# A change to a kernel

A Trainium2 kernel in Tile for eight cores. Each change is traced through the code before it is run; then its result is given, and at the end why.

## The inputs

From the reference program:

~~~python
kernel_name = 'mk_flamingo_gated_d1_seqx_r8_45d129'
~~~

The reference program's inputs, by name, type and shape, before any split over the cores:

~~~text
x: bfloat16 [2, 256, 256]
ctx_512: bfloat16 [2, 512, 64]
g_xattn: bfloat16 [1]
g_ffn: bfloat16 [1]
L0_xattn_Wq: bfloat16 [2048, 256]
L0_xattn_w_kc_q: bfloat16 [16, 128, 192]
L0_xattn_w_kc_kv: bfloat16 [16, 128, 64]
L0_xattn_W_qr: bfloat16 [16, 192, 64]
L0_xattn_W_kr: bfloat16 [16, 64, 64]
L0_xattn_Wo: bfloat16 [256, 2048]
L0_ffn_gate_w: bfloat16 [64, 256]
L0_ffn_gu_w: bfloat16 [64, 128, 256]
L0_ffn_dp_w: bfloat16 [64, 256, 64]
L0_ffn_sh_gate_w: bfloat16 [64, 256]
L0_ffn_sh_up_w: bfloat16 [64, 256]
L0_ffn_sh_down_w: bfloat16 [256, 64]
L0_ffn_sh_gate1_w: bfloat16 [1, 256]
~~~

## The kernel

This version passes the check below.

~~~python
import numpy as np
from concourse import mybir
from concourse.masks import make_identity
AF = mybir.ActivationFunctionType
ALU = mybir.AluOpType
AX = mybir.AxisListType
BF = mybir.dt.bfloat16
F32 = mybir.dt.float32
ALL = ("core_a", "core_b", "hbm")
def input_shard_spec():
    return {
        "x": ("core_a", ("core_b", "hbm"), None),
        "ctx_512": ("core_a", None, None),
        "L0_xattn_Wq": (ALL, None),
        "L0_xattn_w_kc_q": (ALL, None, None),
        "L0_xattn_w_kc_kv": (ALL, None, None),
        "L0_xattn_W_qr": (ALL, None, None),
        "L0_xattn_W_kr": (ALL, None, None),
        "L0_xattn_Wo": (None, ALL),
        "L0_ffn_gu_w": (ALL, None, None),
        "L0_ffn_dp_w": (ALL, None, None),
    }
def rope_table():
    d = np.arange(0, 64, 2, dtype=np.float32)
    inv = 1.0 / 10000.0 ** (d / 64)
    t = np.arange(512, dtype=np.float32)
    fr = t[:, None] * inv[None, :].astype(np.float32)
    sin, cos = np.sin(fr), np.cos(fr)
    sin[:, :16] *= -1.0
    tab = np.stack([cos.reshape(128, 4, 32), sin.reshape(128, 4, 32)], axis=1)
    return np.ascontiguousarray(tab.astype(np.float32)).reshape(128, 256)
ENG = mybir.EngineType
def kernel(tc, ins, outs):
    nc = tc.nc
    tab_d = nc.inline_tensor(rope_table(), name="rope_tab")
    with tc.sbuf_pool(name="sb", bufs=1) as sb, tc.psum_pool(name="ps", bufs=1) as ps:
        with tc.manual_schedule(engines={ENG.PE, ENG.DVE, ENG.Activation, ENG.Pool, ENG.SP}):
            body(tc, nc, ins, outs[0], tab_d, sb, ps)
def body(tc, nc, ins, out, tab_d, sb, ps):
    V, A, G, T = nc.vector, nc.scalar, nc.gpsimd, nc.tensor
    mm = T.matmul
    def S(shape, dt, name):
        return sb.tile(shape, dt, name=name)
    cnt = [0]
    def P(bank, shape=(128, 512), dt=F32):
        cnt[0] += 1
        return ps.tile(list(shape), dt, tag=f"b{bank}", bufs=1, name=f"p{bank}_{cnt[0]}")
    x_own = S([64, 260], BF, "x_own")
    ctx = S([128, 4, 64], BF, "ctx")
    tab = S([128, 2, 4, 32], F32, "tab")
    wq = S([128, 2, 256], BF, "wq")
    wkq = S([128, 2, 192], BF, "wkq")
    wkv = S([128, 2, 64], BF, "wkv")
    wqr = S([96, 2, 2, 64], BF, "wqr")
    wkr = S([64, 2, 64], BF, "wkr")
    wo = S([128, 2, 256], BF, "wo")
    s1 = S([128, 256], BF, "s1")
    s2 = S([65, 256], BF, "s2")
    shd = S([128, 2, 64], BF, "shd")
    guw = S([128, 8, 256], BF, "guw")
    dpw = S([128, 2, 8, 64], BF, "dpw")
    gx = S([128, 2], BF, "gx")
    D1, D2 = nc.sync.dma_start, nc.scalar.dma_start
    A.preload_act_table_set("natural_log_exp_and_others")
    D1(out=x_own[:, 0:256], in_=ins["x"][0])
    D2(out=wqr[:], in_=ins["L0_xattn_W_qr"][:].rearrange("h (c p) r -> p h c r", c=2))
    D1(out=wkr[:], in_=ins["L0_xattn_W_kr"][:].rearrange("h d r -> d h r"))
    D2(out=wkq[:], in_=ins["L0_xattn_w_kc_q"][:].rearrange("h k q -> k h q"))
    D1(out=wq[:], in_=ins["L0_xattn_Wq"][:].rearrange("(h k) d -> k h d", h=2))
    D2(out=ctx[:], in_=ins["ctx_512"][0].rearrange("(p j) d -> p j d", j=4))
    D1(out=tab[:].rearrange("p a j d -> p (a j d)"), in_=tab_d[:])
    D1(out=wo[:], in_=ins["L0_xattn_Wo"][:].rearrange("(c n) k -> n c k", c=2))
    D1(out=gx[:, 0:1], in_=ins["g_xattn"][:].unsqueeze(0).to_broadcast([128, 1]))
    D1(out=gx[:, 1:2], in_=ins["g_ffn"][:].unsqueeze(0).to_broadcast([128, 1]))
    for k in range(2):
        D1(out=guw[:, 4 * k:4 * k + 4], in_=ins["L0_ffn_gu_w"][4 * k:4 * k + 4].rearrange("e i d -> i e d"))
    D1(out=wkv[:], in_=ins["L0_xattn_w_kc_kv"][:].rearrange("h k d -> k h d"))
    D1(out=s1[0:64, :], in_=ins["L0_ffn_gate_w"][:])
    D1(out=s1[64:128, :], in_=ins["L0_ffn_sh_gate_w"][:])
    D1(out=s2[0:64, :], in_=ins["L0_ffn_sh_up_w"][:])
    D1(out=s2[64:65, :], in_=ins["L0_ffn_sh_gate1_w"][:])
    D1(out=shd[:], in_=ins["L0_ffn_sh_down_w"][:].rearrange("(c p) i -> p c i", c=2))
    for c in range(2):
        D1(out=dpw[:, c], in_=ins["L0_ffn_dp_w"][:, 128 * c:128 * c + 128, :].rearrange("e p i -> p e i"))
    ident = S([128, 128], BF, "ident")
    ident2 = S([128, 64], BF, "ident2")
    ones = S([128, 128], BF, "ones")
    sel = S([128, 4, 128], BF, "sel")
    selt = S([128, 4, 64], BF, "selt")
    i16 = S([128, 16], BF, "i16")
    eps = S([128, 1], F32, "eps")
    wtr = S([128, 8, 64], BF, "wtr")
    q0 = S([128, 8, 64], BF, "q0")
    q1 = S([128, 8, 64], BF, "q1")
    ka0 = S([128, 4, 128], BF, "ka0")
    ka1 = S([128, 4, 128], BF, "ka1")
    kv = S([128, 4, 132], BF, "kv")
    dum = S([128, 512], BF, "dum")
    xnT_all = S([128, 8, 2, 64], BF, "xnT_all")
    o_all = S([128, 8, 260], BF, "o_all")
    xn1T_all = S([128, 8, 2, 64], BF, "xn1T_all")
    rec = S([128, 4, 256], BF, "rec")
    fin_all = S([64, 8, 256], BF, "fin_all")
    V.memset(dum[:], 0.0)
    V.memset(eps[:], 1e-5)
    V.memset(x_own[:, 256:260], 0.0)
    make_identity(nc, ident[:])
    def dummy(n, cols=512, bank=7):
        pd = P(bank)
        for _ in range(n):
            mm(pd[:, 0:cols], dum[:, 0:128], dum[:, 0:cols], start=True, stop=True)
    with tc.collective(
        replica_groups=[list(range(8))],
        shared_outs=[xnT_all[:], o_all[:], xn1T_all[:], rec[:], fin_all[:], q0[0:64], q1[64:128], wtr[0:8]],
        sems=10,
    ) as cc:
        sems = cc.sems
        bc = cc.remote_dma_broadcast_einops
        G.memset(ka0[64:128], 1.0)
        G.memset(ka1[0:64], 1.0)
        G.memset(kv[:, :, 128:129], 1.0)
        G.memset(ones[:], 1.0 / 256)
        G.memset(wtr[:], 0.0)
        dummy(7)
        st = S([64, 6], F32, "st")
        ag = S([64, 2], F32, "ag")
        lv = S([64, 2], F32, "lv")
        V.bn_stats(st[:], x_own[:, 0:256])
        V.bn_aggr(ag[:], st[:])
        A.activation(lv[:, 0:1], ag[:, 1:2], AF.Ln, bias=eps[0:64])
        A.activation(lv[:, 1:2], lv[:, 0:1], AF.Exp, scale=-0.5)
        xc = S([64, 256], BF, "xc")
        V.tensor_scalar(xc[:], x_own[:, 0:256], ag[:, 0:1], None, op0=ALU.subtract)
        dg = S([64, 64], BF, "dg")
        V.tensor_scalar(dg[:], ident[0:64, 0:64], lv[:, 1:2], None, op0=ALU.mult)
        wT = S([64, 512], BF, "wT")
        pw = P(2, (64, 512), BF)
        for h in range(2):
            for c in range(2):
                T.transpose(pw[:, 192 * h + 96 * c:192 * h + 96 * c + 96], wqr[:, h, c, :], ident[0:96, 0:96])
        for h in range(2):
            T.transpose(pw[:, 384 + 64 * h:448 + 64 * h], wkr[:, h, :], ident[0:64, 0:64])
        pt = P(6, (128, 2, 64))
        for c in range(2):
            mm(pt[:, c], xc[:, 128 * c:128 * c + 128], dg[:], start=True, stop=True)
        xT = S([128, 2, 64], BF, "xT")
        A.copy(wT[:], pw[:])
        V.tensor_copy(xT[:], pt[:])
        bc(xnT_all[:], xT[:], remote_sem=sems[0], repeat="R p c t -> S p R c t")
        r1 = S([128, 4, 64], F32, "r1")
        r2 = S([128, 4, 64], F32, "r2")
        def pairs(ap):
            return ap.rearrange("p j (a b) -> p j a b", b=2)
        def dup(ap, n):
            return ap.unsqueeze(3).to_broadcast([128, 4, n, 2])
        G.tensor_tensor(pairs(r1[:]), pairs(ctx[:]), dup(tab[:, 0], 32), op=ALU.mult)
        G.tensor_tensor(i16[:], ident[:, 0:16], ident[:, 16:32], op=ALU.add)
        for k in range(2, 8):
            G.tensor_tensor(i16[:], i16[:], ident[:, 16 * k:16 * k + 16], op=ALU.add)
        G.memset(selt[:], 0.0)
        for t in range(4):
            G.tensor_copy(selt[:, t, 16 * t:16 * t + 16], i16[:])
        t1 = S([96, 2, 2, 256], BF, "t1")
        p1 = [P(0, (96, 2, 256)), P(1, (96, 2, 256))]
        for h in range(2):
            for c in range(2):
                mm(p1[h][:, c], wkq[:, h, 96 * c:96 * c + 96], wq[:, h, :], start=True, stop=True)
        p2 = P(3, (96, 2, 2, 64))
        for h in range(2):
            for c in range(2):
                mm(p2[:, h, c], wT[:, 192 * h + 96 * c:192 * h + 96 * c + 96], wT[:, 384 + 64 * h:448 + 64 * h], start=True, stop=True)
        bcw = S([96, 2, 2, 64], BF, "bcw")
        A.copy(t1[:, 0], p1[0][:])
        V.tensor_copy(t1[:, 1], p1[1][:])
        A.copy(bcw[:], p2[:])
        V.tensor_tensor(pairs(r2[:, :, 0:32]), pairs(ctx[:, :, 32:64]), dup(tab[:, 1, :, 0:16], 16), op=ALU.mult)
        V.tensor_tensor(pairs(r2[:, :, 32:64]), pairs(ctx[:, :, 0:32]), dup(tab[:, 1, :, 16:32], 16), op=ALU.mult)
        p3 = [P(4, (128, 2, 64)), P(5, (128, 2, 64))]
        mh = S([128, 2, 128], BF, "mh")
        for c in range(2):
            for h in range(2):
                for k in range(2):
                    mm(p3[c][:, h], t1[:, h, k, 128 * c:128 * c + 128], bcw[:, h, k, :], start=(k == 0), stop=(k == 1))
        A.copy(mh[:, 0].rearrange("p (h k) -> p h k", h=2), p3[0][:])
        V.tensor_copy(mh[:, 1].rearrange("p (h k) -> p h k", h=2), p3[1][:])
        V.tensor_tensor(kv[:, :, 0:64], r1[:], r2[:], op=ALU.add)
        V.tensor_copy(kv[:, :, 64:128], kv[:, :, 0:64])
        cc.wait_inc(sems[0], 16, acquire=[xnT_all[:]])
        pqs = [P(0, (128, 4, 64)), P(1, (128, 4, 64))]
        for k in range(2):
            for c in range(2):
                mm(pqs[k][:], mh[:, c, :], xnT_all[:, 4 * k:4 * k + 4, c, :], start=(c == 0), stop=(c == 1))
        qs = S([128, 8, 64], BF, "qs")
        V.tensor_copy(qs[:, 0:4], pqs[0][:])
        A.copy(qs[:, 4:8], pqs[1][:])
        bc(q0[0:64], qs[0:64], remote_sem=sems[1], rearrange="R p S t -> S p R t")
        bc(q1[64:128], qs[64:128], remote_sem=sems[2], rearrange="R p S t -> S p R t")
        G.tensor_tensor(ident2[:], ident[:, 0:64], ident[:, 64:128], op=ALU.add)
        pkv = P(2, (128, 4, 128), BF)
        for j in range(4):
            T.transpose(pkv[:, j], kv[:, j, 0:128], ident[:])
        V.tensor_copy(ka0[0:64], pkv[0:64])
        A.copy(ka1[64:128], pkv[64:128])
        ga = S([128, 12], F32, "ga")
        tg = S([128, 2], F32, "tg")
        A.activation(ga[:, 0:2], gx[:], AF.Abs)
        A.activation(ga[:, 2:4], ga[:, 0:2], AF.Exp, scale=-2.0)
        A.activation(ga[:, 4:6], gx[:], AF.Sign)
        A.activation(ga[:, 6:8], ga[:, 2:4], AF.Ln, bias=1.0)
        A.activation(ga[:, 8:10], ga[:, 6:8], AF.Exp, scale=-1.0)
        G.tensor_tensor(ga[:, 10:12], ga[:, 2:4], ga[:, 4:6], op=ALU.mult)
        G.tensor_tensor(ga[:, 10:12], ga[:, 4:6], ga[:, 10:12], op=ALU.subtract)
        G.tensor_tensor(tg[:], ga[:, 10:12], ga[:, 8:10], op=ALU.mult)
        po = P(3, (128, 2, 2, 128), BF)
        pm = P(6, (128, 2))
        for h in range(2):
            for c in range(2):
                T.transpose(po[:, h, c], wo[:, c, 128 * h:128 * h + 128], ident[:])
            for c in range(2):
                mm(pm[:, h:h + 1], wo[:, c, 128 * h:128 * h + 128], ones[:, 0:1], start=(c == 0), stop=(c == 1))
        woT = S([128, 2, 260], BF, "woT")
        wom = S([128, 2], F32, "wom")
        V.tensor_copy(wom[:], pm[:])
        V.tensor_copy(woT[:, :, 256:257], wom[:].unsqueeze(2))
        for h in range(2):
            V.tensor_scalar(woT[:, h, 0:256], po[:, h].rearrange("p c n -> p (c n)"), wom[:, h:h + 1], None, op0=ALU.subtract)
        guT = S([128, 4, 2, 2, 128], BF, "guT")
        dT = S([128, 4, 2, 128], BF, "dT")
        ws = S([128, 2, 193], BF, "ws")
        shdT = S([64, 2, 128], BF, "shdT")
        def prep_gu(p, bank, eng):
            pw = P(bank, (128, 2, 2, 128), BF)
            for e in range(2):
                for c in range(2):
                    T.transpose(pw[:, e, c], guw[:, 2 * p + e, 128 * c:128 * c + 128], ident[:])
            eng(guT[:, p].rearrange("p c g (e i) -> p e (c g) i", e=2), pw[:].rearrange("p e c (g i) -> p e (c g) i", g=2))
        def prep_d(c, bank, eng):
            pw = P(bank, (128, 4, 128), BF)
            for p in range(4):
                T.transpose(pw[:, p], dpw[:, c, 2 * p:2 * p + 2, :].rearrange("p e i -> p (e i)"), ident[:])
            eng(dT[:, :, c, :], pw[:])
        def prep_s(bank, eng):
            pw = P(bank, (128, 1024), BF)
            for c in range(2):
                T.transpose(pw[:, 256 * c:256 * c + 128], s1[:, 128 * c:128 * c + 128], ident[:])
                T.transpose(pw[:, 256 * c + 128:256 * c + 193], s2[:, 128 * c:128 * c + 128], ident[0:65, 0:65])
                T.transpose(pw[0:64, 512 + 128 * c:640 + 128 * c], shd[:, c, :], ident[:])
            eng(ws[:], pw[:, 0:512].rearrange("p (c n) -> p c n", c=2)[:, :, 0:193])
            eng(shdT[:].rearrange("p c n -> p (c n)"), pw[0:64, 512:768])
        prep_gu(0, 5, A.copy)
        cc.wait_inc(sems[1], 16, acquire=[q0[0:64]])
        cc.wait_inc(sems[2], 16, acquire=[q1[64:128]])
        nm = S([128, 8], F32, "nm")
        ctxn = S([128, 4, 2, 64], BF, "ctxn")
        ctxT = S([128, 4, 128], BF, "ctxT")
        ex = S([128, 4, 2, 4, 128], BF, "ex")
        def scores(r):
            pa = P(r % 3)
            mm(pa[64:128], q0[0:64, r, :], ka0[0:64].rearrange("p j l -> p (j l)"), start=True, stop=True)
            mm(pa[0:64], q1[64:128, r, :], ka1[64:128].rearrange("p j l -> p (j l)"), start=True, stop=True)
            V.tensor_reduce(nm[:, r:r + 1], pa[:], axis=AX.X, op=ALU.max, negate=True)
        def diag(g):
            rs = slice(2 * g, 2 * g + 2)
            V.tensor_tensor(q0[64:128, rs], ident2[64:128].unsqueeze(1).to_broadcast([64, 2, 64]),
                            nm[64:128, rs].unsqueeze(2).to_broadcast([64, 2, 64]), op=ALU.mult)
            G.tensor_tensor(q1[0:64, rs], ident2[0:64].unsqueeze(1).to_broadcast([64, 2, 64]),
                            nm[0:64, rs].unsqueeze(2).to_broadcast([64, 2, 64]), op=ALU.mult)
        def expo(g):
            for h, (q, ka) in enumerate(((q0, ka0), (q1, ka1))):
                pb = P(3 + h, (128, 4, 128))
                for j in range(4):
                    mm(pb[:, j], ka[:, j, :], q[:, 2 * g:2 * g + 2, :].rearrange("p r t -> p (r t)"), start=True, stop=True)
                A.activation(ex[:, g, h], pb[:], AF.Exp)
        pcs = {}
        pc5 = []
        def pv(g):
            if g == 0:
                pc5.append(P(5, (128, 3, 2, 65)))
            pc = pc5[0][:, g] if g < 3 else P(0, (128, 2, 65))[:]
            pcs[g] = pc
            for h in range(2):
                for j in range(4):
                    mm(pc[:, h], ex[:, g, h, j, :], kv[:, j, 64:129], start=(j == 0), stop=(j == 3))
        def norm(g):
            pc = pcs[g]
            ri = S([128, 2], F32, f"ri{g}")
            V.reciprocal(ri[:], pc[:, :, 64])
            V.tensor_tensor(ctxn[:, g], pc[:, :, 0:64], ri[:].unsqueeze(2).to_broadcast([128, 2, 64]), op=ALU.mult)
        def oproj(g, bank):
            pct = P(bank, (128, 128), BF)
            T.transpose(pct[:], ctxn[:, g].rearrange("p h d -> p (h d)"), ident[:])
            V.tensor_copy(ctxT[:, g], pct[:])
        def cols(r):
            return ctxT[:, r // 2, 64 * (r % 2):64 * (r % 2) + 64]
        def oproj2(g):
            for r in (2 * g, 2 * g + 1):
                for c in range(2):
                    mm(pxT[:, c], o_all[:, r, 128 * c:128 * c + 128], cols(r), start=False, stop=(r == 7 and c == 1))
        def resid(g):
            for r in (2 * g, 2 * g + 1):
                mm(px[:], cols(r), o_all[:, r, 0:257], start=False, stop=(r == 7))
        scores(0)
        scores(1)
        po2 = P(4, (128, 257))
        for h in range(2):
            mm(po2[64 * h:64 * h + 64, :], wkv[:, h, :], woT[:, h, 0:257], start=True, stop=True)
        osb = S([128, 260], BF, "osb")
        G.memset(osb[:, 256:260], 0.0)
        A.activation(osb[:, 0:257], po2[:], AF.Copy, scale=tg[:, 0:1])
        bc(o_all[:], osb[:], remote_sem=sems[3], repeat="R p f -> S p R f")
        diag(0)
        scores(2)
        prep_s(7, A.copy)
        scores(3)
        prep_gu(1, 6, A.copy)
        scores(4)
        expo(0)
        diag(1)
        pxT = P(7, (128, 2, 64))
        for c in range(2):
            mm(pxT[:, c], xc[:, 128 * c:128 * c + 128], ident[0:64, 0:64], start=(c == 0), stop=False)
        scores(5)
        scores(6)
        expo(1)
        diag(2)
        scores(7)
        pv(0)
        expo(2)
        diag(3)
        pv(1)
        norm(0)
        norm(1)
        cc.wait_inc(sems[3], 16, acquire=[o_all[:]])
        oproj(0, 6)
        oproj(1, 6)
        expo(3)
        px = P(2, (64, 257))
        mm(px[:], ident[0:64, 0:64], x_own[:, 0:257], start=True, stop=False)
        oproj2(0)
        oproj2(1)
        pv(2)
        norm(2)
        oproj(2, 6)
        resid(0)
        oproj2(2)
        pv(3)
        norm(3)
        resid(1)
        oproj(3, 6)
        resid(2)
        oproj2(3)
        G.memset(sel[:], 0.0)
        for p in range(4):
            G.tensor_copy(
                sel[0:8, p, :].rearrange("p (e i) -> p e i", e=2),
                ident[0:8, 2 * p:2 * p + 2].unsqueeze(2).to_broadcast([8, 2, 64]),
            )
        sq = S([128, 2, 64], BF, "sq")
        A.activation(sq[:], pxT[:], AF.Square)
        prep_gu(2, 3, V.tensor_copy)
        pvr = P(5, (128, 64))
        for c in range(2):
            mm(pvr[:], ones[:], sq[:, c], start=(c == 0), stop=(c == 1))
        resid(3)
        lv2 = S([128, 2, 64], F32, "lv2")
        A.activation(lv2[:, 0], pvr[:], AF.Ln, bias=eps[:])
        A.activation(lv2[:, 1], lv2[:, 0], AF.Exp, scale=-0.5)
        xn1T = S([128, 2, 64], BF, "xn1T")
        V.tensor_tensor(xn1T[:], pxT[:], lv2[:, 1].unsqueeze(1).to_broadcast([128, 2, 64]), op=ALU.mult)
        bc(xn1T_all[:], xn1T[:], remote_sem=sems[4], repeat="R p c t -> S p R c t")
        pr = P(5, (64, 193))
        for c in range(2):
            mm(pr[:], xn1T[:, c, :], ws[:, c, :], start=(c == 0), stop=(c == 1))
        nmx = S([64, 1], F32, "nmx")
        V.tensor_reduce(nmx[:], pr[:, 0:64], axis=AX.X, op=ALU.max, negate=True)
        le = S([64, 64], F32, "le")
        A.activation(le[:], pr[:, 0:64], AF.Exp, bias=nmx[:])
        A.preload_act_table_set("silu_and_others")
        t8 = S([64, 8], F32, "t8")
        V.max(t8[:], pr[:, 0:64])
        wu = S([64, 64], F32, "wu")
        wsum = S([64, 2], F32, "wsum")
        V.scalar_tensor_tensor(wu[:], pr[:, 0:64], t8[:, 7:8], le[:], op0=ALU.is_ge, op1=ALU.mult, accum_out=wsum[:, 0:1])
        prep_gu(3, 4, V.tensor_copy)
        V.reciprocal(wsum[:, 1:2], wsum[:, 0:1])
        wn = S([64, 64], BF, "wn")
        V.tensor_scalar(wn[:], wu[:], wsum[:, 1:2], tg[0:64, 1:2], op0=ALU.mult, op1=ALU.mult)
        pwt = P(3, (64, 64), BF)
        T.transpose(pwt[:], wn[:], ident[0:64, 0:64])
        wts = S([64, 64], BF, "wts")
        V.tensor_copy(wts[:], pwt[:])
        bc(wtr[0:8], wts[:], remote_sem=sems[5], rearrange="R (S e) t -> S e R t", sizes={"S": 8})
        xm = S([64, 1], F32, "xm")
        x1 = S([64, 256], F32, "x1")
        V.tensor_copy(xm[:], px[:, 256:257])
        prep_d(0, 0, V.tensor_copy)
        V.tensor_scalar(x1[:], px[:, 0:256], xm[:], None, op0=ALU.add)
        prep_d(1, 1, V.tensor_copy)
        cc.wait_inc(sems[4], 16, acquire=[xn1T_all[:]])
        xv = xn1T_all[:].rearrange("p r c (t i) -> p c t r i", t=4)
        wv = wtr[:].rearrange("p r (t i) -> p t r i", t=4)
        its, iws, sgs, pds = {}, {}, {}, {}
        part = S([128, 4, 256], BF, "part")
        def gate(f, p):
            pg = P(p % 2, (128, 2, 8, 16))
            for c in range(2):
                mm(pg[:], guT[:, p, c, 0, :], xv[:, c, 2 * f:2 * f + 2], start=(c == 0), stop=(c == 1))
            sgs[p] = S([128, 256], BF, f"sg{f}{p}")
            A.activation(sgs[p][:], pg[:].rearrange("p t r i -> p (t r i)"), AF.Silu)
        def up(f, p):
            pu = P(2 + p % 2, (128, 2, 8, 16))
            for c in range(2):
                mm(pu[:], guT[:, p, c, 1, :], xv[:, c, 2 * f:2 * f + 2], start=(c == 0), stop=(c == 1))
            its[p] = S([128, 256], BF, f"it{f}{p}")
            V.tensor_tensor(its[p][:], pu[:].rearrange("p t r i -> p (t r i)"), sgs[p][:], op=ALU.mult)
        def wgt(f, p):
            pwb = P(4, (128, 2, 8, 16))
            mm(pwb[:], sel[:, p, :], wv[:, 2 * f:2 * f + 2], start=True, stop=True)
            wb = S([128, 256], BF, f"wb{f}{p}")
            A.copy(wb[:], pwb[:].rearrange("p t r i -> p (t r i)"))
            iws[p] = S([128, 256], BF, f"iw{f}{p}")
            V.tensor_tensor(iws[p][:], its[p][:], wb[:], op=ALU.mult)
        def down(f, p):
            if p == 0:
                pds[f] = P(6 + f, (128, 2, 256))
            for t in range(2):
                mm(pds[f][:, t], iws[p][:, 128 * t:128 * t + 128], dT[:, p].rearrange("p c n -> p (c n)"),
                   start=(p == 0 and t == 0), stop=(p == 3 and t == 1))
        def send(f):
            V.tensor_copy(part[:, 2 * f:2 * f + 1], pds[f][:, 0:1])
            A.copy(part[:, 2 * f + 1:2 * f + 2], pds[f][:, 1:2])
            bc(rec[:, 2 * f:2 * f + 2], part[:, 2 * f:2 * f + 2], remote_sem=sems[6 + f],
               rearrange="R (S i) t f -> S (R i) t f", sizes={"S": 8})
        gate(0, 0)
        up(0, 0)
        gate(0, 1)
        up(0, 1)
        gate(0, 2)
        up(0, 2)
        cc.wait_inc(sems[5], 16, acquire=[wtr[0:8]])
        wgt(0, 0)
        gate(0, 3)
        up(0, 3)
        wgt(0, 1)
        wgt(0, 2)
        down(0, 0)
        wgt(0, 3)
        down(0, 1)
        gate(1, 0)
        up(1, 0)
        down(0, 2)
        gate(1, 1)
        up(1, 1)
        down(0, 3)
        wgt(1, 0)
        gate(1, 2)
        send(0)
        up(1, 2)
        wgt(1, 1)
        gate(1, 3)
        up(1, 3)
        down(1, 0)
        wgt(1, 2)
        down(1, 1)
        wgt(1, 3)
        shs = S([64, 64], BF, "shs")
        A.activation(shs[:], pr[:, 64:128], AF.Silu)
        sm = S([64, 3], F32, "sm")
        A.activation(sm[:, 0:1], pr[:, 192:193], AF.Tanh, scale=0.5)
        shi = S([64, 64], BF, "shi")
        V.tensor_tensor(shi[:], pr[:, 128:192], shs[:], op=ALU.mult)
        down(1, 2)
        psi = P(0, (64, 64), BF)
        T.transpose(psi[:], shi[:], ident[0:64, 0:64])
        shiT = S([64, 64], BF, "shiT")
        V.tensor_copy(shiT[:], psi[:])
        down(1, 3)
        psh = P(1, (64, 256))
        mm(psh[:], shiT[:], shdT[:].rearrange("p c n -> p (c n)"), start=True, stop=True)
        send(1)
        V.tensor_scalar(sm[:, 1:2], sm[:, 0:1], 0.5, 0.5, op0=ALU.mult, op1=ALU.add)
        V.tensor_scalar(sm[:, 2:3], sm[:, 1:2], tg[0:64, 1:2], None, op0=ALU.mult)
        base = S([64, 256], F32, "base")
        V.scalar_tensor_tensor(base[:], psh[:], sm[:, 2:3], x1[:], op0=ALU.mult, op1=ALU.add)
        fin = S([64, 256], BF, "fin")
        for f in range(2):
            pf = P(2 + f, (64, 256))
            cc.wait_inc(sems[6 + f], 16, acquire=[rec[:, 2 * f:2 * f + 2]])
            rows = slice(32 * f, 32 * f + 32)
            for t in range(2):
                mm(pf[rows], selt[:, 2 * f + t, rows], rec[:, 2 * f + t, :], start=(t == 0), stop=(t == 1))
            V.tensor_tensor(fin[rows], pf[rows], base[rows], op=ALU.add)
            bc(fin_all[rows], fin[rows], remote_sem=sems[8 + f], repeat="R p f -> S p R f")
        for f in range(2):
            cc.wait_inc(sems[8 + f], 16, acquire=[fin_all[32 * f:32 * f + 32]])
    ov = out[:, :, :].rearrange("b (r t) d -> t (b r) d", t=64)
    nc.scalar.dma_start(out=ov[0:32], in_=fin_all[0:32])
    nc.sync.dma_start(out=ov[32:64], in_=fin_all[32:64])
~~~

## The check

Each version is built for the chip and then run in the instruction-level simulator with its race detector on. The run must end, and the outputs must be finite and agree with the reference within bounds. A version can fail by a data race, a semaphore race, a deadlock, NaN or inf, wrong values, a read of memory that it has not written, or a refusal by the build. The simulator fills memory that was never written with NaN and refuses most reads of bytes that still belong to an earlier tile. Tile gives a tile its slot at its first write; tiles of one tag take their slots in the order in which the code first writes them, while other ready work may be reordered; a deadlock over slots is found when the kernel is built. The race detector takes semaphore waits and drains, with what follows from them, as order. Queue order serves between TensorE's matmuls and transposes, except in the row-tile case below; on another engine it does not order a compute instruction's write after an earlier compute instruction's read, whatever the distance. It also counts as data races, when nothing orders them, two engines on one PSUM bank and 32-partition quadrant, reads included; two matmuls from different row tiles of one tiling mode into one bank and quadrant; and two Pool instructions in which different Q7 cores both read or both write the same 16 partitions, the cores being counted from each operand's start partition. A wait on an engine's compute instruction covers its earlier compute instructions. Most reads of SBUF or PSUM bytes last written under another tensor's name are refused, padding included.

## Change 1, to the kernel above

~~~diff
--- before.py
+++ after.py
@@ -310,44 +310,43 @@
         bc(o_all[:], osb[:], remote_sem=sems[3], repeat="R p f -> S p R f")
         diag(0)
         scores(2)
-        prep_s(7, A.copy)
+        prep_gu(1, 6, A.copy)
         scores(3)
-        prep_gu(1, 6, A.copy)
+        diag(1)
         scores(4)
         expo(0)
-        diag(1)
+        scores(5)
+        diag(2)
+        prep_s(7, A.copy)
+        scores(6)
+        expo(1)
         pxT = P(7, (128, 2, 64))
         for c in range(2):
             mm(pxT[:, c], xc[:, 128 * c:128 * c + 128], ident[0:64, 0:64], start=(c == 0), stop=False)
-        scores(5)
-        scores(6)
-        expo(1)
-        diag(2)
         scores(7)
+        diag(3)
         pv(0)
         expo(2)
-        diag(3)
+        norm(0)
         pv(1)
-        norm(0)
         norm(1)
+        expo(3)
+        oproj(0, 2)
+        oproj(1, 2)
+        px = P(6, (64, 257))
+        mm(px[:], ident[0:64, 0:64], x_own[:, 0:257], start=True, stop=False)
         cc.wait_inc(sems[3], 16, acquire=[o_all[:]])
-        oproj(0, 6)
-        oproj(1, 6)
-        expo(3)
-        px = P(2, (64, 257))
-        mm(px[:], ident[0:64, 0:64], x_own[:, 0:257], start=True, stop=False)
+        pv(2)
+        norm(2)
         oproj2(0)
         oproj2(1)
-        pv(2)
-        norm(2)
-        oproj(2, 6)
-        resid(0)
-        oproj2(2)
+        oproj(2, 2)
         pv(3)
         norm(3)
+        oproj2(2)
+        resid(0)
+        oproj(3, 2)
         resid(1)
-        oproj(3, 6)
-        resid(2)
         oproj2(3)
         G.memset(sel[:], 0.0)
         for p in range(4):
@@ -361,16 +360,23 @@
         pvr = P(5, (128, 64))
         for c in range(2):
             mm(pvr[:], ones[:], sq[:, c], start=(c == 0), stop=(c == 1))
-        resid(3)
         lv2 = S([128, 2, 64], F32, "lv2")
         A.activation(lv2[:, 0], pvr[:], AF.Ln, bias=eps[:])
         A.activation(lv2[:, 1], lv2[:, 0], AF.Exp, scale=-0.5)
+        resid(2)
+        resid(3)
+        prep_d(0, 0, V.tensor_copy)
+        prep_d(1, 1, V.tensor_copy)
+        prep_gu(3, 4, A.copy)
         xn1T = S([128, 2, 64], BF, "xn1T")
         V.tensor_tensor(xn1T[:], pxT[:], lv2[:, 1].unsqueeze(1).to_broadcast([128, 2, 64]), op=ALU.mult)
         bc(xn1T_all[:], xn1T[:], remote_sem=sems[4], repeat="R p c t -> S p R c t")
-        pr = P(5, (64, 193))
+        pr = P(7, (64, 193))
         for c in range(2):
             mm(pr[:], xn1T[:, c, :], ws[:, c, :], start=(c == 0), stop=(c == 1))
+        xm = S([64, 1], F32, "xm")
+        x1 = S([64, 256], F32, "x1")
+        V.tensor_copy(xm[:], px[:, 256:257])
         nmx = S([64, 1], F32, "nmx")
         V.tensor_reduce(nmx[:], pr[:, 0:64], axis=AX.X, op=ALU.max, negate=True)
         le = S([64, 64], F32, "le")
@@ -381,21 +387,10 @@
         wu = S([64, 64], F32, "wu")
         wsum = S([64, 2], F32, "wsum")
         V.scalar_tensor_tensor(wu[:], pr[:, 0:64], t8[:, 7:8], le[:], op0=ALU.is_ge, op1=ALU.mult, accum_out=wsum[:, 0:1])
-        prep_gu(3, 4, V.tensor_copy)
         V.reciprocal(wsum[:, 1:2], wsum[:, 0:1])
         wn = S([64, 64], BF, "wn")
         V.tensor_scalar(wn[:], wu[:], wsum[:, 1:2], tg[0:64, 1:2], op0=ALU.mult, op1=ALU.mult)
-        pwt = P(3, (64, 64), BF)
-        T.transpose(pwt[:], wn[:], ident[0:64, 0:64])
-        wts = S([64, 64], BF, "wts")
-        V.tensor_copy(wts[:], pwt[:])
-        bc(wtr[0:8], wts[:], remote_sem=sems[5], rearrange="R (S e) t -> S e R t", sizes={"S": 8})
-        xm = S([64, 1], F32, "xm")
-        x1 = S([64, 256], F32, "x1")
-        V.tensor_copy(xm[:], px[:, 256:257])
-        prep_d(0, 0, V.tensor_copy)
-        V.tensor_scalar(x1[:], px[:, 0:256], xm[:], None, op0=ALU.add)
-        prep_d(1, 1, V.tensor_copy)
+        dummy(4, 512, 5)
         cc.wait_inc(sems[4], 16, acquire=[xn1T_all[:]])
         xv = xn1T_all[:].rearrange("p r c (t i) -> p c t r i", t=4)
         wv = wtr[:].rearrange("p r (t i) -> p t r i", t=4)
@@ -414,7 +409,7 @@
             its[p] = S([128, 256], BF, f"it{f}{p}")
             V.tensor_tensor(its[p][:], pu[:].rearrange("p t r i -> p (t r i)"), sgs[p][:], op=ALU.mult)
         def wgt(f, p):
-            pwb = P(4, (128, 2, 8, 16))
+            pwb = P(4 + p % 2, (128, 2, 8, 16))
             mm(pwb[:], sel[:, p, :], wv[:, 2 * f:2 * f + 2], start=True, stop=True)
             wb = S([128, 256], BF, f"wb{f}{p}")
             A.copy(wb[:], pwb[:].rearrange("p t r i -> p (t r i)"))
@@ -422,23 +417,56 @@
             V.tensor_tensor(iws[p][:], its[p][:], wb[:], op=ALU.mult)
         def down(f, p):
             if p == 0:
-                pds[f] = P(6 + f, (128, 2, 256))
+                if f == 0:
+                    both = P(6, (128, 2, 256))
+                    pds[f] = [both[:, 0], both[:, 1], both]
+                else:
+                    pds[f] = [P(7, (128, 256))[:], P(6, (128, 256))[:]]
             for t in range(2):
-                mm(pds[f][:, t], iws[p][:, 128 * t:128 * t + 128], dT[:, p].rearrange("p c n -> p (c n)"),
-                   start=(p == 0 and t == 0), stop=(p == 3 and t == 1))
+                mm(pds[f][t], iws[p][:, 128 * t:128 * t + 128], dT[:, p].rearrange("p c n -> p (c n)"),
+                   start=(p == 0 and (f == 1 or t == 0)), stop=(p == 3 and (f == 1 or t == 1)))
         def send(f):
-            V.tensor_copy(part[:, 2 * f:2 * f + 1], pds[f][:, 0:1])
-            A.copy(part[:, 2 * f + 1:2 * f + 2], pds[f][:, 1:2])
+            if f == 0:
+                A.copy(part[:, 0:2], pds[0][2][:])
+            else:
+                V.tensor_copy(part[:, 2], pds[1][0])
+                A.copy(part[:, 3], pds[1][1])
             bc(rec[:, 2 * f:2 * f + 2], part[:, 2 * f:2 * f + 2], remote_sem=sems[6 + f],
                rearrange="R (S i) t f -> S (R i) t f", sizes={"S": 8})
+        def combine(f):
+            pf = P(5 - f, (64, 256))
+            cc.wait_inc(sems[6 + f], 16, acquire=[rec[:, 2 * f:2 * f + 2]])
+            rows = slice(32 * f, 32 * f + 32)
+            for t in range(2):
+                mm(pf[rows], selt[:, 2 * f + t, rows], rec[:, 2 * f + t, :], start=(t == 0), stop=(t == 1))
+            V.tensor_tensor(fin[rows], pf[rows], base[rows], op=ALU.add)
+            bc(fin_all[rows], fin[rows], remote_sem=sems[8 + f], repeat="R p f -> S p R f")
         gate(0, 0)
         up(0, 0)
+        pwt = P(5, (64, 64), BF)
+        T.transpose(pwt[:], wn[:], ident[0:64, 0:64])
+        wts = S([64, 64], BF, "wts")
+        V.tensor_copy(wts[:], pwt[:])
+        bc(wtr[0:8], wts[:], remote_sem=sems[5], rearrange="R (S e) t -> S e R t", sizes={"S": 8})
+        shs = S([64, 64], BF, "shs")
+        sm = S([64, 3], F32, "sm")
+        A.activation(shs[:], pr[:, 64:128], AF.Silu)
+        A.activation(sm[:, 0:1], pr[:, 192:193], AF.Tanh, scale=0.5)
+        shi = S([64, 64], BF, "shi")
+        V.tensor_tensor(shi[:], pr[:, 128:192], shs[:], op=ALU.mult)
         gate(0, 1)
         up(0, 1)
+        psi = P(5, (64, 64), BF)
+        T.transpose(psi[:], shi[:], ident[0:64, 0:64])
+        shiT = S([64, 64], BF, "shiT")
+        V.tensor_copy(shiT[:], psi[:])
         gate(0, 2)
         up(0, 2)
         cc.wait_inc(sems[5], 16, acquire=[wtr[0:8]])
         wgt(0, 0)
+        psh = P(7, (64, 256))
+        mm(psh[:], shiT[:], shdT[:].rearrange("p c n -> p (c n)"), start=True, stop=True)
+        V.tensor_scalar(x1[:], px[:, 0:256], xm[:], None, op0=ALU.add)
         gate(0, 3)
         up(0, 3)
         wgt(0, 1)
@@ -446,15 +474,19 @@
         down(0, 0)
         wgt(0, 3)
         down(0, 1)
+        V.tensor_scalar(sm[:, 1:2], sm[:, 0:1], 0.5, 0.5, op0=ALU.mult, op1=ALU.add)
+        V.tensor_scalar(sm[:, 2:3], sm[:, 1:2], tg[0:64, 1:2], None, op0=ALU.mult)
+        base = S([64, 256], F32, "base")
+        V.scalar_tensor_tensor(base[:], psh[:], sm[:, 2:3], x1[:], op0=ALU.mult, op1=ALU.add)
         gate(1, 0)
         up(1, 0)
         down(0, 2)
         gate(1, 1)
         up(1, 1)
         down(0, 3)
+        send(0)
         wgt(1, 0)
         gate(1, 2)
-        send(0)
         up(1, 2)
         wgt(1, 1)
         gate(1, 3)
@@ -463,34 +495,12 @@
         wgt(1, 2)
         down(1, 1)
         wgt(1, 3)
-        shs = S([64, 64], BF, "shs")
-        A.activation(shs[:], pr[:, 64:128], AF.Silu)
-        sm = S([64, 3], F32, "sm")
-        A.activation(sm[:, 0:1], pr[:, 192:193], AF.Tanh, scale=0.5)
-        shi = S([64, 64], BF, "shi")
-        V.tensor_tensor(shi[:], pr[:, 128:192], shs[:], op=ALU.mult)
         down(1, 2)
-        psi = P(0, (64, 64), BF)
-        T.transpose(psi[:], shi[:], ident[0:64, 0:64])
-        shiT = S([64, 64], BF, "shiT")
-        V.tensor_copy(shiT[:], psi[:])
+        fin = S([64, 256], BF, "fin")
+        combine(0)
         down(1, 3)
-        psh = P(1, (64, 256))
-        mm(psh[:], shiT[:], shdT[:].rearrange("p c n -> p (c n)"), start=True, stop=True)
         send(1)
-        V.tensor_scalar(sm[:, 1:2], sm[:, 0:1], 0.5, 0.5, op0=ALU.mult, op1=ALU.add)
-        V.tensor_scalar(sm[:, 2:3], sm[:, 1:2], tg[0:64, 1:2], None, op0=ALU.mult)
-        base = S([64, 256], F32, "base")
-        V.scalar_tensor_tensor(base[:], psh[:], sm[:, 2:3], x1[:], op0=ALU.mult, op1=ALU.add)
-        fin = S([64, 256], BF, "fin")
-        for f in range(2):
-            pf = P(2 + f, (64, 256))
-            cc.wait_inc(sems[6 + f], 16, acquire=[rec[:, 2 * f:2 * f + 2]])
-            rows = slice(32 * f, 32 * f + 32)
-            for t in range(2):
-                mm(pf[rows], selt[:, 2 * f + t, rows], rec[:, 2 * f + t, :], start=(t == 0), stop=(t == 1))
-            V.tensor_tensor(fin[rows], pf[rows], base[rows], op=ALU.add)
-            bc(fin_all[rows], fin[rows], remote_sem=sems[8 + f], repeat="R p f -> S p R f")
+        combine(1)
         for f in range(2):
             cc.wait_inc(sems[8 + f], 16, acquire=[fin_all[32 * f:32 * f + 32]])
     ov = out[:, :, :].rearrange("b (r t) d -> t (b r) d", t=64)
~~~

### Trace

1. Hunks, in order.
 - Attention: `prep_gu(1, 6, ...)`, `prep_s(7, ...)`, `diag`, `norm`, `pv` and the o_all wait move; `oproj` goes from bank 6 to bank 2, `px` from bank 2 to bank 6.
 - Router: `resid(2)`, `resid(3)`, `prep_d` and `prep_gu(3, 4, A.copy)` come earlier; `pr` goes from bank 5 to 7; `xm` comes earlier.
 - `pwt`, `wts` and the sems[5] send move after `up(0, 0)`; `dummy(4, 512, 5)` is new.
 - `wgt` uses banks 4 and 5. `down` uses one tile in bank 6 for f=0 and two tiles, banks 7 and 6, for f=1. `send(0)` is one ScalarE copy.
 - `combine(f)` uses banks 5 and 4. The shared expert (`shs`, `sm`, `shi`, `psi`, `psh`, `x1`, `base`) moves into the gate phase. `combine(0)` precedes `down(1, 3)` and `send(1)`.

2. Slots, banks 0 to 3. Every tag has bufs=1, so each older tile must have its last access before the next tile's first write.
 - Bank 0: scores 0, 3, 6 (each ended by its `tensor_reduce`), `pv(3)` ended by `norm(3)`, `prep_d(0, 0)` ended by its copy, gates 0 and 2.
 - Bank 1: scores 1, 4, 7, `prep_d(1, 1)`, gates 1 and 3.
 - Bank 2: `pkv`, scores 2 and 5, then four `pct` tiles, each ended by `V.tensor_copy(ctxT[:, g], pct[:])`, then `up`. Scores(5) precedes `oproj(0, 2)`.
 - Bank 3: `po`, `expo` h=0, `prep_gu(2, 3)`, `up` with p odd. No old access follows a new first write.

3. Banks 4 to 7, where the reassignments are.
 - Bank 4: `po2`, `expo` h=1 through expo(3), `prep_gu(3, 4)`, wgt p=0 and 2, `combine(1)`.
 - Bank 5: `prep_gu(0)`, `pc5` (last read `norm(2)`), `pvr` (read by the Ln), dummy, `pwt` (read into wts), `psi` (read into shiT), then `wgt(0, 1)`. The last wgt tile is `wgt(1, 3)`, before `combine(0)`.
 - Bank 6: `pm`, `prep_gu(1)`, `px`, `both`, then `pds[1][1]`. Does px outlive its slot? Its last read is `V.tensor_scalar(x1[:], px[:, 0:256], ...)`, after psh and before `gate(0, 3)`; `both` is first written in `down(0, 0)`, later. `both` is read in `send(0)`, before `down(1, 0)`.
 - Bank 7: dummy, `prep_s`, `pxT`, `pr`, `psh`, `pds[1][0]`. pxT's last read is the xn1T multiply, before pr's matmul. pr's last read is shi, before gate(0, 1); psh comes after `wgt(0, 0)`. psh's last read is `base`, before `gate(1, 0)`.
 With program order on all five engines, every slot wait points backward, so no cycle forms.

4. Does pxT in bank 7 meet prep_s? The order is `prep_s(7)`, scores(6), expo(1), `pxT = P(7...)`. Both ScalarE copies of prep_s are ahead of pxT's first matmul, and the slot makes that matmul wait. ws is ready long before pr.

5. Accumulation bits.
 - pxT: c=0 starts and clears the bank, c=1 with start=False overwrites, the oproj2 calls add. No other tile enters bank 7 until pr.
 - px in bank 6 opens with start=True; no bank 6 matmul of another tile comes between it and `resid(3)`, as oproj went to bank 2.
 - `both`: p=0, t=0 starts; the Trainium skill's PSUM page says this clears the whole 2 KiB bank over the written quadrants, so t=1 overwrites. p=1 to 3 add.
 - f=1: `start=(p == 0 and (f == 1 or t == 0))` is true for both t at p=0, which is right for two tiles in two banks.

6. Could two engines meet in one bank? pv(1) now follows norm(0), and both use pc5 in bank 5: TensorE write after VectorE read, in one tile. Tile serializes any same-bank pair of engines within a tensor, so pv(1) waits. pr is read by ScalarE (shs, sm) and VectorE (shi); that is one tile and falls under the same rule. send(1) reads bank 7 on VectorE and bank 6 on ScalarE, which are different banks. send(0) reads bank 6 from ScalarE alone.

7. Row tiles. scores puts rows 0 to 63 into quadrants 2 and 3, and rows 64 to 127 into quadrants 0 and 1, in each bank alike. px, pxT's opener, pwt, psi and psh all contract over partitions 0 to 63. None brings a row-64 operand into a quadrant used by row 0 in its bank. combine and oproj contract over 128.

8. Data before use in the attention part.
 - diag(1) needs nm[2:4], and scores(3) precedes it. diag(2) follows scores(5), diag(3) follows scores(7). expo(g) always follows diag(g).
 - oproj2(0) and the first resid follow the sems[3] wait.
 - norm(2) precedes oproj(2, 2), and norm(3) precedes oproj(3, 2). All eight resid steps precede xm.

9. Data before use in the expert part. its[p], sgs[p] and iws[p] are dict entries replaced per f. wgt(0, 0..3) all precede up(1, 0). down(0, 3) precedes wgt(1, 0). down(1, 3) comes after wgt(1, 3). Names carry f and p, so there is no sharing. dT and guT p=3 are complete before gate(0, 3) and down(0, 0).

10. Shared expert: shs, sm[0], shi, psi, shiT, psh, x1, sm[1], sm[2], base in that order. combine closes over `base` and `fin`; both are assigned before `combine(0)` is called. Shapes: pds[0][2][:] is [128, 2, 256] into part[:, 0:2], same shape; part[:, 2] is [128, 256] from a [128, 256] AP. PSUM reads are by VectorE and ScalarE only.

11. Cross-core waits. sems[5] is sent after gate(0, 0), hence after the sems[4] wait; every core sends xn1T before that wait, so there is no cycle. combine(0) waits on sems[6], sent by `send(0)` earlier on every core. send(1) sits behind combine(0), but sems[6] does not depend on any send(1). The final waits on sems[8] and sems[9] follow both combines. Each semaphore keeps one set of increments and one wait.

12. Remote writes against local accesses. rec[:, 2:4] may arrive while matmuls read rec[:, 0:2]; the bytes differ. part[:, 2] and part[:, 3] are written while the first broadcast reads part[:, 0:2]; disjoint too. wtr is cleared by `G.memset(wtr[:], 0.0)`. Can a peer's wts come earlier? A peer's wts depends on every core's osb. osb's ScalarE write of column 256 waits on the later Pool memset of osb, which covers the wtr memset.

13. ScalarE tables: prep_gu(3) is a copy before le. Silu and Tanh come after the silu preload, as the order requires. VectorE operands keep partition starts 0, or 64 in diag, or 32 in combine(1) for all operands.

14. Weighing: no fault was met. The riskiest new access is px held in bank 6 through the router; it closes with the x1 read standing before `down(0, 0)`. Next is pr in bank 7, closed by shi standing before psh. The remaining doubt is the send order 6, 8, 7, 9 inside the collective, on which the Trainium skill does not say anything against. The forecast is a pass.

Verdict before the run: it passes the check (chance of passing: 86 in 100).

### Result

The version passed the check.

## Why change 1 passed

A near version deadlocked:

~~~text
concourse.bass_interp.DeadlockException: Deadlock detected!
Tile p2_50_585 (needed by I-586, InstMatmult from kernel.py::408) is waiting for a slot of tag 'b2' of pool 'ps' (bufs=1); all of that tag's slots are held by p2_38_458.
If the tiles on a line above must be live at the same time, raise bufs= for their tag or give some of them another tag.
Core 0, ins I-587, InstMatmult from kernel.py::408 deadlocked waiting for instruction I-586, InstMatmult from kernel.py::408 to start in instruction I-587
Core 0, ins I-589, InstTensorTensor from kernel.py::410 deadlocked waiting for instruction I-587, InstMatmult from kernel.py::408 to complete in instruction I-589
[cut]
~~~

From that version to this one:

~~~diff
--- before.py
+++ after.py
@@ -332,7 +332,7 @@
         norm(1)
         expo(3)
-        oproj(0, 6)
-        oproj(1, 6)
-        px = P(2, (64, 257))
+        oproj(0, 2)
+        oproj(1, 2)
+        px = P(6, (64, 257))
         mm(px[:], ident[0:64, 0:64], x_own[:, 0:257], start=True, stop=False)
         cc.wait_inc(sems[3], 16, acquire=[o_all[:]])
@@ -341,10 +341,10 @@
         oproj2(0)
         oproj2(1)
-        oproj(2, 6)
+        oproj(2, 2)
         pv(3)
         norm(3)
         oproj2(2)
         resid(0)
-        oproj(3, 6)
+        oproj(3, 2)
         resid(1)
         oproj2(3)
~~~

The place most likely to break is the bank that holds `px`. The change moves its last read, `V.tensor_scalar(x1[:], px[:, 0:256], xm[:], None, op0=ALU.add)`, from before the gates to after `up(0, 2)` and `wgt(0, 0)`. In bank 6 that is harmless: the next tile of the tag, `both = P(6, (128, 2, 256))`, is first written in `down(0, 0)`, which stands after `x1`.

The near version differs only in that swap: `px = P(2, (64, 257))`, with `oproj` in bank 6. There `up(0, 0)` needs `P(2 + p % 2, ...)`, bank 2, while `px` still holds it. VectorE must first run the multiply into `its[0]`, which needs `up(0, 0)`'s matmuls, before it reaches `x1`, which frees the slot. The message shows this: `p2_50_585` waits for 'b2', held by `p2_38_458`, and I-589, InstTensorTensor, waits on I-587. The names settle which these are, since `P` puts the bank and its running call count in each: counted through the code, `px` is call 38 and the `pu` of `up(0, 0)` is call 50. By the hunk headers of the diff, line 408 is the matmul in `up` and line 410 its multiply.

The rule is the stated slot rule, shown by the message, with `bufs=1` and the fixed queue order in the code. The old kernel also had `px` in bank 2, but there `x1` preceded `gate(0, 0)`.

The trace in hindsight. The forecast was right. Step 3 decided it: it asked whether `px` outlives its slot, and closed that with `x1` standing before `down(0, 0)`; step 14 ranked the same access as the riskiest. The near version confirms that choice.

Step 1 has one false item: it lists "`resid(2)`, `resid(3)`" among what comes "earlier". Both move later: `resid(2)` from before `oproj2(3)`, and `resid(3)` from before `lv2`, to after the second `lv2` activation. Nothing later rests on this, since all eight `resid` steps still precede `xm`.

The doubt in step 14 about the send order 6, 8, 7, 9 is settled by the pass for the simulator only; a chip was not run.

To carry over. When a PSUM tile's last read is moved later past other work in a single-buffer tag, find the next tile of that bank and check that no instruction queued ahead of the moved read needs that tile's slot.
